# Second pass of the slot-expert stage: subtraction of the peak and exponential split into two column halves, with the semaphore counts between Vector, Scalar, GpSimd and Tensor engines changed to match

A Trainium2 kernel in raw Bass, reviewed for correctness before it was run.

## The reference

~~~python
import numpy as np
import jax
import jax.numpy as jnp
def _softmax(x, axis=-1):
    return jax.nn.softmax(x, axis=axis)
def _gelu(x):
    return jax.nn.gelu(x, approximate=True)
def _silu(x):
    return jax.nn.silu(x)
def _sigmoid(x):
    return jax.nn.sigmoid(x)
def _layernorm(x, axis=-1, eps=1e-05):
    m = jnp.mean(x, axis=axis, keepdims=True)
    v = jnp.var(x, axis=axis, keepdims=True)
    return (x - m) / jnp.sqrt(v + eps)
def _scatter_add(tgt, idx, src, axis=0):
    return tgt.at[idx].add(src)
def _segment_sum(src, seg, n):
    return jax.ops.segment_sum(src, seg, n)
kernel_name = 'mk_seq_preln_d2_jaxref_r8_9247a7'
def setup_inputs(seed: int=0):
    np.random.seed(seed)
    _w = jnp.asarray
    def _L0_attn_setup():
        import jax, jax.numpy as jnp
        import numpy as np
        import math
        EMBED_DIM = 128
        NUM_HEADS = 16
        HEAD_DIM = EMBED_DIM // NUM_HEADS
        def alibi_slopes(num_heads: int) -> np.ndarray:
            def slopes_pow2(n):
                start = 2.0 ** (-2.0 ** (-(math.log2(n) - 3)))
                return [start * start ** i for i in range(n)]
            if math.log2(num_heads).is_integer():
                return np.array(slopes_pow2(num_heads), dtype=np.float32)
            closest = 2 ** math.floor(math.log2(num_heads))
            extra = slopes_pow2(2 * closest)[closest:]
            return np.array(slopes_pow2(closest) + extra[:num_heads - closest], dtype=np.float32)
        key = jax.random.key(seed)
        ks = jax.random.split(key, 9)
        B, S, E = (2, 256, EMBED_DIM)
        scale = 1.0 / math.sqrt(E)
        x = jax.random.normal(ks[0], (B, S, E), dtype=jnp.float32)
        Wq = jax.random.normal(ks[1], (E, E), dtype=jnp.float32) * scale
        Wk = jax.random.normal(ks[2], (E, E), dtype=jnp.float32) * scale
        Wv = jax.random.normal(ks[3], (E, E), dtype=jnp.float32) * scale
        Wo = jax.random.normal(ks[4], (E, E), dtype=jnp.float32) * scale
        bq = jax.random.normal(ks[5], (E,), dtype=jnp.float32) * 0.01
        bk = jax.random.normal(ks[6], (E,), dtype=jnp.float32) * 0.01
        bv = jax.random.normal(ks[7], (E,), dtype=jnp.float32) * 0.01
        bo = jax.random.normal(ks[8], (E,), dtype=jnp.float32) * 0.01
        return {'x': x, 'Wq': Wq, 'bq': bq, 'Wk': Wk, 'bk': bk, 'Wv': Wv, 'bv': bv, 'Wo': Wo, 'bo': bo}
    _L0_attn_in = _L0_attn_setup()
    def _L0_ffn_setup():
        import jax, jax.numpy as jnp
        import numpy as np
        EMBED = 128
        D_FF = 4 * EMBED
        N_EXPERTS = 8
        TOP_K = 2
        B, S = (2, 128)
        key = jax.random.key(seed)
        ks = jax.random.split(key, 10)
        sc_d = 1.0 / np.sqrt(EMBED)
        sc_h = 1.0 / np.sqrt(D_FF)
        return {'inputs': jax.random.normal(ks[0], (B, S, EMBED), jnp.float32), 'rw1': jax.random.normal(ks[1], (EMBED, D_FF), jnp.float32) * sc_d, 'rb1': jnp.zeros((D_FF,), jnp.float32), 'rw2': jax.random.normal(ks[2], (D_FF, N_EXPERTS), jnp.float32) * sc_h, 'rb2': jnp.zeros((N_EXPERTS,), jnp.float32), 'W1': jax.random.normal(ks[3], (N_EXPERTS, EMBED, D_FF), jnp.float32) * sc_d, 'b1': jnp.zeros((N_EXPERTS, D_FF), jnp.float32), 'W2': jax.random.normal(ks[4], (N_EXPERTS, D_FF, EMBED), jnp.float32) * sc_h, 'b2': jnp.zeros((N_EXPERTS, EMBED), jnp.float32)}
    _L0_ffn_in = _L0_ffn_setup()
    def _L1_attn_setup():
        import jax, jax.numpy as jnp
        import numpy as np
        B, N, DIM, H, DH = (2, 256, 128, 16, 64)
        INNER = H * DH
        EPS = 1e-12
        MAX_LOG_SCALE = np.log(1.0 / 0.01)
        key = jax.random.key(seed)
        k1, k2, k3, k4 = jax.random.split(key, 4)
        x = jax.random.normal(k1, (B, N, DIM), dtype=jnp.float32)
        w_qkv = jax.random.normal(k2, (DIM, 3 * INNER), dtype=jnp.float32) * DIM ** (-0.5)
        w_out = jax.random.normal(k3, (INNER, DIM), dtype=jnp.float32) * INNER ** (-0.5)
        b_out = jax.random.normal(k4, (DIM,), dtype=jnp.float32) * 0.01
        logit_scale = jnp.full((H, 1, 1), jnp.log(10.0), dtype=jnp.float32)
        return {'x': x, 'w_qkv': w_qkv, 'w_out': w_out, 'b_out': b_out, 'logit_scale': logit_scale}
    _L1_attn_in = _L1_attn_setup()
    def _L1_ffn_setup():
        import jax, jax.numpy as jnp
        import numpy as np
        T, Z, D_DIM = (8, 256, 128)
        N_EXP, P_SLOT, H = (64, 32, 128)
        LN_EPS = 1e-05
        key = jax.random.key(seed)
        k = jax.random.split(key, 5)
        s = 0.02
        return {'x': jax.random.normal(k[0], (T, Z, D_DIM), dtype=jnp.float32), 'phi_w': jax.random.normal(k[1], (N_EXP * P_SLOT, D_DIM), dtype=jnp.float32) * s, 'phi_b': jax.random.normal(k[2], (N_EXP * P_SLOT,), dtype=jnp.float32) * s, 'expert_w': jax.random.normal(k[3], (N_EXP, D_DIM, H), dtype=jnp.float32) * s, 'expert_b': jax.random.normal(k[4], (N_EXP, H), dtype=jnp.float32) * s}
    _L1_ffn_in = _L1_ffn_setup()
    _d = {'L0_attn_x': _L0_attn_in['x'], 'L0_attn_Wq': _L0_attn_in['Wq'], 'L0_attn_bq': _L0_attn_in['bq'], 'L0_attn_Wk': _L0_attn_in['Wk'], 'L0_attn_bk': _L0_attn_in['bk'], 'L0_attn_Wv': _L0_attn_in['Wv'], 'L0_attn_bv': _L0_attn_in['bv'], 'L0_attn_Wo': _L0_attn_in['Wo'], 'L0_attn_bo': _L0_attn_in['bo'], 'L0_ffn_rw1': _L0_ffn_in['rw1'], 'L0_ffn_rb1': _L0_ffn_in['rb1'], 'L0_ffn_rw2': _L0_ffn_in['rw2'], 'L0_ffn_rb2': _L0_ffn_in['rb2'], 'L0_ffn_W1': _L0_ffn_in['W1'], 'L0_ffn_b1': _L0_ffn_in['b1'], 'L0_ffn_W2': _L0_ffn_in['W2'], 'L0_ffn_b2': _L0_ffn_in['b2'], 'L1_attn_w_qkv': _L1_attn_in['w_qkv'], 'L1_attn_w_out': _L1_attn_in['w_out'], 'L1_attn_b_out': _L1_attn_in['b_out'], 'L1_attn_logit_scale': _L1_attn_in['logit_scale'], 'L1_ffn_phi_w': _L1_ffn_in['phi_w'], 'L1_ffn_phi_b': _L1_ffn_in['phi_b'], 'L1_ffn_expert_w': _L1_ffn_in['expert_w'], 'L1_ffn_expert_b': _L1_ffn_in['expert_b']}
    _x0 = _d['L0_attn_x']
    _d['L0_attn_x'] = jax.random.normal(jax.random.fold_in(jax.random.key(seed), 1), (16, 512, 128), dtype=_x0.dtype)
    del _x0
    return _d
def reference(L0_attn_x, L0_attn_Wq, L0_attn_bq, L0_attn_Wk, L0_attn_bk, L0_attn_Wv, L0_attn_bv, L0_attn_Wo, L0_attn_bo, L0_ffn_rw1, L0_ffn_rb1, L0_ffn_rw2, L0_ffn_rb2, L0_ffn_W1, L0_ffn_b1, L0_ffn_W2, L0_ffn_b2, L1_attn_w_qkv, L1_attn_w_out, L1_attn_b_out, L1_attn_logit_scale, L1_ffn_phi_w, L1_ffn_phi_b, L1_ffn_expert_w, L1_ffn_expert_b):
    def _L0_attn_ref(x, Wq, bq, Wk, bk, Wv, bv, Wo, bo):
        import jax, jax.numpy as jnp
        import numpy as np
        import math
        EMBED_DIM = 128
        NUM_HEADS = 16
        HEAD_DIM = EMBED_DIM // NUM_HEADS
        def alibi_slopes(num_heads: int) -> np.ndarray:
            def slopes_pow2(n):
                start = 2.0 ** (-2.0 ** (-(math.log2(n) - 3)))
                return [start * start ** i for i in range(n)]
            if math.log2(num_heads).is_integer():
                return np.array(slopes_pow2(num_heads), dtype=np.float32)
            closest = 2 ** math.floor(math.log2(num_heads))
            extra = slopes_pow2(2 * closest)[closest:]
            return np.array(slopes_pow2(closest) + extra[:num_heads - closest], dtype=np.float32)
        B, S, E = x.shape
        H, D = (NUM_HEADS, HEAD_DIM)
        q = (x @ Wq.T + bq).reshape(B, S, H, D).transpose(0, 2, 1, 3)
        k = (x @ Wk.T + bk).reshape(B, S, H, D).transpose(0, 2, 1, 3)
        v = (x @ Wv.T + bv).reshape(B, S, H, D).transpose(0, 2, 1, 3)
        slopes = jnp.asarray(alibi_slopes(H))
        pos = jnp.arange(S, dtype=jnp.float32)
        rel = jnp.abs(pos[None, :] - pos[:, None])
        bias = -slopes[:, None, None] * rel[None, :, :]
        scores = jnp.einsum('bhqd,bhkd->bhqk', q, k) / math.sqrt(D)
        scores = scores + bias[None]
        causal = jnp.tril(jnp.ones((S, S), dtype=bool))
        scores = jnp.where(causal[None, None], scores, -jnp.inf)
        probs = jax.nn.softmax(scores, axis=-1)
        out = jnp.einsum('bhqk,bhkd->bhqd', probs, v)
        out = out.transpose(0, 2, 1, 3).reshape(B, S, E)
        return out @ Wo.T + bo
    def _L0_ffn_ref(inputs, rw1, rb1, rw2, rb2, W1, b1, W2, b2):
        import jax, jax.numpy as jnp
        import numpy as np
        EMBED = 128
        D_FF = 4 * EMBED
        N_EXPERTS = 8
        TOP_K = 2
        B, S = (2, 128)
        Bb, Ss, D = inputs.shape
        T = Bb * Ss
        xf = inputs.reshape(T, D)
        score = jax.nn.relu(xf @ rw1 + rb1) @ rw2 + rb2
        _, topi = jax.lax.top_k(score, TOP_K)
        mask = jnp.zeros(score.shape, bool).at[jnp.arange(T)[:, None], topi].set(True)
        gate = jax.nn.softmax(jnp.where(mask, score, -jnp.inf), axis=-1)
        out = jnp.zeros_like(xf)
        for e in range(N_EXPERTS):
            h = jax.nn.relu(xf @ W1[e] + b1[e])
            y = h @ W2[e] + b2[e]
            out = out + gate[:, e:e + 1] * y
        return out.reshape(Bb, Ss, D)
    def _L1_attn_ref(x, w_qkv, w_out, b_out, logit_scale):
        import jax, jax.numpy as jnp
        import numpy as np
        B, N, DIM, H, DH = (2, 256, 128, 16, 64)
        INNER = H * DH
        EPS = 1e-12
        MAX_LOG_SCALE = np.log(1.0 / 0.01)
        b, n, dim = x.shape
        h = logit_scale.shape[0]
        qkv = x @ w_qkv
        q, k, v = jnp.split(qkv, 3, axis=-1)
        split_heads = lambda t: t.reshape(b, n, h, -1).transpose(0, 2, 1, 3)
        q, k, v = (split_heads(q), split_heads(k), split_heads(v))
        qn = q / jnp.maximum(jnp.linalg.norm(q, axis=-1, keepdims=True), EPS)
        kn = k / jnp.maximum(jnp.linalg.norm(k, axis=-1, keepdims=True), EPS)
        scale = jnp.exp(jnp.minimum(logit_scale, MAX_LOG_SCALE))
        cos_dots = jnp.einsum('bhid,bhjd->bhij', qn, kn) * scale
        attn = jax.nn.softmax(cos_dots, axis=-1)
        out = jnp.einsum('bhij,bhjd->bhid', attn, v)
        out = out.transpose(0, 2, 1, 3).reshape(b, n, -1)
        return out @ w_out + b_out
    def _L1_ffn_ref(x, phi_w, phi_b, expert_w, expert_b):
        import jax, jax.numpy as jnp
        import numpy as np
        T, Z, D_DIM = (8, 256, 128)
        N_EXP, P_SLOT, H = (64, 32, 128)
        LN_EPS = 1e-05
        t, z, d = x.shape
        n = expert_w.shape[0]
        p = phi_w.shape[0] // n
        logits = (jnp.einsum('tzd,ed->tze', x, phi_w) + phi_b).reshape(t, z, n, p)
        D = jax.nn.softmax(logits, axis=3)
        C = jax.nn.softmax(logits, axis=2)
        X_tilde = jnp.einsum('tznp,tzd->npd', D, x)
        X_tilde = jnp.clip(X_tilde, -33000.0, 65000.0)
        mu = jnp.mean(X_tilde, axis=-1, keepdims=True)
        var = jnp.mean(jnp.square(X_tilde - mu), axis=-1, keepdims=True)
        X_tilde = (X_tilde - mu) * jax.lax.rsqrt(var + LN_EPS)
        X_tilde = jnp.tanh(X_tilde)
        Y_tilde = jnp.einsum('npd,ndH->npH', X_tilde, expert_w) + expert_b[:, None, :]
        Y = jnp.einsum('tznp,npH->tzH', C, Y_tilde)
        return Y
    x = L0_attn_x
    x = x + _L0_attn_ref(_layernorm(x, axis=-1), L0_attn_Wq, L0_attn_bq, L0_attn_Wk, L0_attn_bk, L0_attn_Wv, L0_attn_bv, L0_attn_Wo, L0_attn_bo)
    x = x + _L0_ffn_ref(_layernorm(x, axis=-1), L0_ffn_rw1, L0_ffn_rb1, L0_ffn_rw2, L0_ffn_rb2, L0_ffn_W1, L0_ffn_b1, L0_ffn_W2, L0_ffn_b2)
    x = x + _L1_attn_ref(_layernorm(x, axis=-1), L1_attn_w_qkv, L1_attn_w_out, L1_attn_b_out, L1_attn_logit_scale)
    x = x + _L1_ffn_ref(_layernorm(x, axis=-1), L1_ffn_phi_w, L1_ffn_phi_b, L1_ffn_expert_w, L1_ffn_expert_b)
    return x
_drawn_inputs = setup_inputs
def setup_inputs(seed=0):
    import zlib
    import numpy as np
    out = dict(_drawn_inputs(seed))
    spreads = {'L0_ffn_rb1': (0.0, 0.1),
     'L0_ffn_rb2': (0.0, 0.1),
     'L0_ffn_b1': (0.0, 0.1),
     'L0_ffn_b2': (0.0, 0.1),
     'L1_attn_logit_scale': (2.3025851249694824, 0.2)}
    factors = {'L0_attn_bq': 4.44,
     'L0_attn_bk': 64.0,
     'L1_attn_b_out': 3.485,
     'L1_ffn_phi_w': 3.264,
     'L1_ffn_phi_b': 30.311}
    for name, (base, spread) in spreads.items():
        noise = np.random.default_rng([zlib.crc32(name.encode()), seed]).standard_normal(out[name].shape)
        drawn = base * np.exp(spread * noise) if base else spread * noise
        out[name] = jnp.asarray(drawn.astype(out[name].dtype))
    for name, factor in factors.items():
        out[name] = (out[name] * factor).astype(out[name].dtype)
    return out
~~~

## The kernel before

This version passed the check below.

Parts that the change does not touch are left out, as marked.

~~~python
import math
from contextlib import ExitStack
import concourse.bass as bass
from concourse import mybir
ALU = mybir.AluOpType
ACT = mybir.ActivationFunctionType
AX = mybir.AxisListType
F32 = mybir.dt.float32
BF16 = mybir.dt.bfloat16
F16 = mybir.dt.float16
F32R = mybir.dt.float32r
P = 128
D = 128
BATCHES = 16
SEQ = 512
TILES = SEQ // P
HEADS = 16
LN_EPS = 1e-5
HD = D // HEADS
PARTS_Q = (0, 0, 0, 1, 1, 2)
PARTS_K = (0, 1, 2, 0, 1, 0)
ROW_ALIBI = len(PARTS_Q) * HD
ROW_MAX = ROW_ALIBI + 3
ROWS = ROW_MAX + 2
ST_AT = {0: 0, 1: 512, 3: 896, 2: 1024}
ST_COLS = 1280
VW = HD + 1
GROUP = 4
GROUPS = HEADS // GROUP
GW = P // GROUP
REPLICAS = len(PARTS_Q) + len(PARTS_K)
WEIGHT_LOADS = 11 + 1 + 4
MAX_HEADS = range(4, 11)
MAX_UNITS = [(qt, h, max(1, 4 // (qt + 1))) for qt in range(TILES) for h in range(0, HEADS, max(1, 4 // (qt + 1)))]
# ... lines 35 to 76 left out
class Memory:
# ... lines 78 to 80 left out
    def sb(self, name, shape, dt=F32):
        return self.ctx.enter_context(self.nc.sbuf_tensor(name, shape, dt))
    def ps(self, name, shape, dt=F32):
        return self.ctx.enter_context(self.nc.psum_tensor(name, shape, dt))
    def sem(self, name):
        self.sems.append(self.nc.alloc_semaphore(name))
# ... lines 87 to 134 left out
def stage_causal_attention(nc, X, ident, x_in, w, c):
    with ExitStack() as ctx:
# ... lines 137 to 154 left out
        parts_dram = nc.dram_tensor("a_parts_dram", [2, P, 3, SEQ], BF16).ap()
# ... lines 156 to 198 left out
        with nc.Block() as block:
# ... lines 200 to 264 left out
            def _(dve):
# ... lines 266 to 285 left out
                def split_shifts(b):
# ... lines 287 to 290 left out
                    nc.vector.tensor_tensor(max_parts[:, :, 1, :], neg_max[:, :, :], max_parts[:, :, 0, :],
                                            ALU.subtract).then_inc(max_parts_ready, 1)
                def keep_values(bb):
                    dve.wait_ge(v_made, bb + 1)
# ... lines 295 to 334 left out
            def _(act):
# ... lines 336 to 353 left out
                def exponentials(bb, h):
# ... lines 355 to 358 left out
                    act.wait_ge(st_a_made, seen + 1)
                    nc.scalar.activation(dst[:, 0:512], ps_st[:, 0:512], ACT.Exp).then_inc(exp_a_done, 1)
                    act.wait_ge(st_b_made, seen + 1)
                    nc.scalar.activation(dst[:, 512:ST_COLS], ps_st[:, 512:ST_COLS], ACT.Exp)\
# ... lines 363 to 527 left out
EXPERTS = 8
FF = 512
FF_TILES = FF // P
UNITS = 1 + EXPERTS
HIDDEN_RING = 3
ACT_TILES = 3
TOP_K = 2
def stage_experts(nc, X, ident, w, c):
    with ExitStack() as ctx:
# ... lines 537 to 581 left out
        ADDS = EXPERTS + 1
# ... lines 583 to 586 left out
        BIAS_AFTER, ROWS_AFTER = 2, 4
        with nc.Block() as block:
# ... lines 589 to 603 left out
            def _(dve):
# ... lines 605 to 612 left out
                def take_gate(b):
# ... lines 614 to 631 left out
                    nc.vector.tensor_tensor(shifted[:, :, :], score[:, :, :],
                                            best[:, :].unsqueeze(2).to_broadcast([P, TILES, EXPERTS]),
                                            ALU.subtract).then_inc(shifted_ready, 1)
                    dve.wait_ge(ties_broken, b + 1)
                    nc.vector.tensor_tensor(above[:, :, :, :], above[:, :, :, :], tied[:, :, :, :], ALU.add)\
# ... lines 637 to 639 left out
                    dve.wait_ge(rank_ready, b + 1)
                    dve.wait_ge(exp_done, b + 1)
                    nc.vector.scalar_tensor_tensor(chosen[:, :, :], rank[:, :, :], TOP_K - 0.5, expd[:, :, :],
                                                   ALU.is_lt, ALU.mult).then_inc(chosen_ready, 1)
# ... lines 644 to 683 left out
                def rows_rest(b):
                    dve.wait_ge(xnT_high_ready, b + 1)
                    nc.vector.tensor_tensor(xnT[1][:, :], ps_rows[:, :], xnT[0][:, :], ALU.subtract).then_inc(xnT_ready, 1)
                ln.run(nc, dve, rows(0), xn, 0)
                rows_rest(0)
                dve.wait_ge(router_loaded, 16 * len(router_loads))
                for u in range(UNITS):
# ... lines 691 to 693 left out
                    dve.wait_ge(w_high_ready, u + 1)
                    nc.vector.tensor_tensor(w1[1][:, u, :], w1_in[:, u, :], w1[0][:, u, :], ALU.subtract).then_inc(w_ready, 1)
                batch(0, False)
                with dve.Fori(1, BATCHES - 1) as b:
# ... lines 698 to 700 left out
            def _(act):
# ... lines 702 to 711 left out
                def batch(b, last):
                    rectify(b, 0)
                    rectify(b, 1)
                    act.wait_ge(shifted_ready, b + 1)
                    nc.scalar.activation(expd[:, :, :], shifted[:, :, :], ACT.Exp).then_inc(exp_done, 1)
                    for u in range(2, UNITS):
                        rectify(b, u)
# ... lines 719 to 801 left out
CHEADS = 16
CHD = 64
CINNER = CHEADS * CHD
PAIR_TILES = CINNER // P
NORM_FLOOR = 1e-12
MAX_SCALE = 100.0
LOG_MAX_SCALE = math.log(MAX_SCALE)
EXP_ROOM = 75.0
BANK_HEADS = 512 // CHD
BANK_PAIRS = 512 // P
RAWS = 4
QK_TILES = 2 * PAIR_TILES
QK_BANKS = 2 * CINNER // 512
V_BANKS = TILES * CINNER // 512
VC = CHD + 1
STEPS = CHEADS
LEAD = 2
UNIT = 256.0
STATISTICS_STEP = 7
NORMALISE_STEP = 9
TURN_STEP = STEPS - LEAD - 1
def stage_cosine_attention(nc, X, ident, w, c):
    with ExitStack() as ctx:
# ... lines 825 to 871 left out
        ROWS_OF = (slice(0, CHD), slice(CHD, P))
        def place(i):
            t, g = i // QK_BANKS, i % QK_BANKS
            is_key, g = g >= QK_BANKS // 2, g % (QK_BANKS // 2)
            return slice(g * BANK_PAIRS, (g + 1) * BANK_PAIRS), slice(t * P, (t + 1) * P), is_key
        def values_piece(front, back, s):
            half = 1 if s < STEPS // 2 else 0
# ... lines 879 to 900 left out
        with nc.Block() as block:
# ... lines 902 to 906 left out
            def _(pool):
# ... lines 908 to 912 left out
                def add_bias(b):
                    pool.wait_ge(ln.ready, b + 1)
                    x = X[:, bass.ds(TILES * b, TILES), :]
                    nc.gpsimd.tensor_tensor(x, x, b_out[:, :].unsqueeze(1).to_broadcast([P, TILES, D]), ALU.add)\
                        .then_inc(bias_added, 1)
                def step(after, b, bb, old, par):
# ... lines 919 to 938 left out
            def _(dve):
                def rows_of(b):
                    return lambda t: X[:, bass.ds(TILES * b + t, 1), :].rearrange("p o d -> p (o d)")
                def step(after, b, bb, old, par):
                    for s in range(STEPS):
# ... lines 944 to 963 left out
                        if after is not None and s == TURN_STEP:
                            low, high = xnT[1 - par][1], xnT[1 - par][0]
                            dve.wait_ge(xnT_high_ready, after + 1)
                            nc.vector.tensor_tensor(low[:, :], ps_front[:, :], high[:, :], ALU.subtract).then_inc(xnT_ready, 1)
                def square_sum(b, i, seen):
                    dve.wait_ge(square_ready, seen + 1)
# ... lines 970 to 975 left out
                def unit_length(b, i):
                    dve.wait_ge(inverse_ready, QK_TILES * b + i + 1)
                    rows = raw[i % RAWS][:, :].rearrange("p (h d) -> p h d", d=CHD)
                    nc.vector.tensor_tensor(rows, rows, inverse[i % 2][:, :].unsqueeze(2).to_broadcast([P, BANK_HEADS, CHD]),
                                            ALU.mult).then_inc(unit_ready, 1)
                def piece_to_sbuf(b, par, i):
# ... lines 982 to 985 left out
                    for odd in range(2):
                        own, other = ROWS_OF[odd], ROWS_OF[1 - odd]
                        low = keys[par][other, pairs, odd, tokens] if is_key else queries_low[par][own, pairs, tokens]
                        last = nc.vector.tensor_tensor(low, whole[own, :, :], high[own, pairs, odd, tokens], ALU.subtract)
                    last.then_inc(qkT_ready, 1)
                    if not is_key:
# ... lines 992 to 1011 left out
                for i, (part, whole) in enumerate(((w_qk, w_qk_in), (w_v, w_v_in))):
                    nc.vector.tensor_copy(part[0][:, :], whole).then_inc(w_high_ready, 1)
                    dve.wait_ge(w_high_ready, i + 1)
                    nc.vector.tensor_tensor(part[1][:, :], whole, part[0][:, :], ALU.subtract).then_inc(w_ready, 1)
                nc.vector.tensor_scalar(log_scale[:, :], log_scale[:, :], LOG_MAX_SCALE, None, ALU.min).then_inc(limited, 1)
                dve.wait_ge(scale_ready, 1)
                nc.vector.tensor_scalar(unit_scale[:, :], scale[:, :], UNIT ** -2, None, ALU.mult).then_inc(shifted, 1)
                nc.vector.tensor_scalar(shift[:, :], scale[:, :], -1.0, EXP_ROOM, ALU.mult, ALU.add).then_inc(shifted, 1)
                dve.wait_ge(shifted, 2)
                nc.vector.tensor_scalar(shift[:, :], shift[:, :], 0.0, None, ALU.min).then_inc(shift_ready, 1)
                pipeline(dve, step)
            @block.scalar
            def _(act):
                act.wait_ge(limited, 1)
                nc.scalar.activation(scale[:, :], log_scale[:, :], ACT.Exp).then_inc(scale_ready, 1)
                act.wait_ge(scale_ready, 1)
                act.wait_ge(shift_ready, 1)
# ... lines 1029 to 1038 left out
                def exponentials(bb, h, half):
                    act.wait_ge(scores_made, 2 * (CHEADS * bb + h) + half + 1)
                    above_zero(act, out_made, CHEADS * bb + h - 1)
                    nc.scalar.activation(probs[h % 2][:, 2 * half:2 * half + 2, :], ps_scores[:, 2 * half:2 * half + 2, :],
                                         ACT.Exp, bias=shift[:, h:h + 1], scale=unit_scale[:, h:h + 1]).then_inc(exp_done, 1)
                def step(after, b, bb, old, par):
                    for s in range(STEPS):
# ... lines 1046 to 1063 left out
                        if values:
# ... lines 1065 to 1068 left out
                            elif bb is not None:
                                act.wait_ge(out_made, CHEADS * bb + CHEADS // 2)
                            heads = slice(half * BANK_HEADS, (half + 1) * BANK_HEADS)
                            nc.scalar.activation(v[:, t, heads, 0:CHD], ps_front[:, :].rearrange("p (h d) -> p h d", d=CHD),
                                                 ACT.Copy).then_inc(v_ready, 1)
# ... lines 1074 to 1078 left out
            def _(pe):
# ... lines 1080 to 1087 left out
                def scores(bb, par, h, half):
                    own, pair, odd = ROWS_OF[h % 2], h // 2, h % 2
                    above_zero(pe, exp_done, 2 * (CHEADS * bb + h) + half - 1)
                    for kt in range(2 * half, 2 * half + 2):
                        key, out = keys[par][:, pair, odd, kt * P:(kt + 1) * P], ps_scores[:, kt, :]
# ... lines 1093 to 1096 left out
                def attend(bb, h):
                    pe.wait_ge(exp_done, 2 * (CHEADS * bb + h + 1))
                    if h % BANK_HEADS == 0:
                        pe.wait_ge(v_ready, V_BANKS * bb + TILES * (h // BANK_HEADS + 1))
# ... lines 1101 to 1197 left out
SEXPERTS = 64
SLOTS = 32
ALL_SLOTS = SEXPERTS * SLOTS
SLOT_TILES = ALL_SLOTS // P
TILE_EXPERTS = P // SLOTS
ROW_TILES = BATCHES * TILES
HALF = ALL_SLOTS // 2
BANK = 512
BANKS = ALL_SLOTS // BANK
BANK_TILES = BANK // P
SLOT_LOW, SLOT_HIGH = -33000.0, 65000.0
def stage_slots(nc, X, ident, w, c, out):
    with ExitStack() as whole:
# ... lines 1211 to 1216 left out
        rowsT = [[sb(f"d_rowsT{i}{n}", [D, P], F32R) for n in ("_high", "_low")] for i in range(3)]
        expd = [sb(f"d_expd{i}", [P, ALL_SLOTS]) for i in range(2)]
        slot_out = sb("d_slot_out", [P, SLOT_TILES, D])
        bias_row, bias_rest = expd[0][0:1, :], expd[1][0:1, :]
        peak = sb("d_peak", [P, 2, SEXPERTS // 2])
        total = sb("d_total", [P, 2, SEXPERTS // 2])
        w_loaded, experts_loaded = sem("d_w_loaded"), sem("d_experts_loaded")
        bias_split, bias_loaded = sem("d_bias_split"), sem("d_bias_loaded")
        ones_ready = sem("d_ones_ready")
        def logits(mm, ps_logits, rows, bank):
            cols = slice(bank * BANK, (bank + 1) * BANK)
            mm(ps_logits[:, cols], rows[0][:, :], phiT[0][:, cols], start=True, stop=False)
            mm(ps_logits[:, cols], rows[0][:, :], phiT[1][:, cols], start=False, stop=False)
            mm(ps_logits[:, cols], rows[1][:, :], phiT[0][:, cols], start=False, stop=False)
            return mm(ps_logits[:, cols], ones[:, :], bias[:, cols], start=False, stop=True)
        def tiles_in_pairs(eng, step, lag):
            for n in range(4):
# ... lines 1234 to 1247 left out
        def rows_rest(pool, sems, n, i):
            high_ready, ready = sems
            pool.wait_ge(high_ready, n + 1)
            nc.gpsimd.tensor_tensor(rowsT[i][1][:, :], xnT[:, bass.ds(P * n, P)], rowsT[i][0][:, :], ALU.subtract)\
                .then_inc(ready, 1)
        def there(n):
            return not isinstance(n, int) or 0 <= n < ROW_TILES
        with ExitStack() as ctx:
            mem = Memory(nc, ctx)
            sb, ps, sem = mem.sb, mem.ps, mem.sem
            xn_all = sb("d_xn_all", [P, ROW_TILES, D])
            expert_w = sb("d_expert_w", [D, SEXPERTS, D])
            expert_b = sb("d_expert_b", [P, SLOT_TILES, D])
            zeros = sb("d_zeros", [P, BANK], BF16)
            slots = sb("d_slots", [P, SLOT_TILES, D])
            expd3 = [*expd, sb("d_expd2", [P, ALL_SLOTS])]
            phiT_in = expd3[2]
            stats = sb("d_slot_stats", [P, SLOT_TILES, 6])
# ... lines 1266 to 1270 left out
            bias_parts = [first_parts[:, 0:ALL_SLOTS], first_parts[:, ALL_SLOTS:2 * ALL_SLOTS],
                          slots[0:1, :, :].rearrange("p s d -> p (s d)").bitcast(BF16)[:, 0:ALL_SLOTS]]
            ps_logits = ps("d_ps_logits", [P, ALL_SLOTS])
            ps_slots = ps("d_ps_slots", [P, SLOT_TILES, D])
            LN_GROUPS = 4
            GROUP_BATCHES = BATCHES // LN_GROUPS
# ... lines 1277 to 1279 left out
            phiT_high_ready, phiT_ready = sem("d_phiT_high_ready"), sem("d_phiT_ready")
            logits_made, peak_ready, shifted, exp_done = (
                sem("d_logits_made"), sem("d_peak_ready"), sem("d_shifted"), sem("d_exp_done"))
            total_ready, inverse_ready, weights_ready, mixed = (
# ... lines 1284 to 1288 left out
            slotsT_made, slotsT_ready, experts_made, slot_out_ready = (
                sem(f"d_{n}") for n in ("slotsT_made", "slotsT_ready", "experts_made", "slot_out_ready"))
            slotsT = expd[0]
            loads = [(phiT_in[:, :], w["phiT"]), (bias_row, w["phi_b"])]
            with nc.Block() as block:
                @block.sync
                def _(sp):
# ... lines 1296 to 1300 left out
                    for j in range(TILE_EXPERTS):
                        src = w["expert_b"].rearrange("(s j) h -> j s h", j=TILE_EXPERTS)[j]
                        sp.dma_start(expert_b[j * SLOTS:(j + 1) * SLOTS, :, :], src.partition_broadcast(SLOTS))\
                            .then_inc(experts_loaded, 16)
                    sp.dma_start(expert_w[:, :, :], w["expert_w"].rearrange("n d h -> d n h")).then_inc(experts_loaded, 16)
                @block.gpsimd
                def _(pool):
# ... lines 1308 to 1313 left out
                    pool.wait_ge(phiT_high_ready, 1)
                    nc.gpsimd.tensor_tensor(phiT[1][:, :], phiT_in[:, :], phiT[0][:, :], ALU.subtract).then_inc(phiT_ready, 1)
                    pool.wait_ge(bias_split, 1)
                    nc.gpsimd.tensor_tensor(bias_rest, bias_row, bias_parts[0], ALU.subtract).then_inc(bias_split, 1)
                    ln.take_rstd(nc, pool, 1)
                    pool.wait_ge(bias_split, 3)
                    nc.gpsimd.tensor_tensor(bias_row, bias_rest, bias_parts[1], ALU.subtract).then_inc(bias_split, 1)
                    for g in range(2, LN_GROUPS):
                        ln.take_rstd(nc, pool, g)
# ... lines 1323 to 1325 left out
                    def step(n, buf):
                        for half in range(2):
                            pool.wait_ge(exp_done, 2 * n + half + 1)
                            pool.wait_ge(inverse_ready, 2 * n + half + 1)
                            e = expd3[buf][:, half * HALF:(half + 1) * HALF].rearrange("p (e s) -> p e s", s=SLOTS)
                            nc.gpsimd.tensor_tensor(e, e, total[:, half, :].unsqueeze(2).to_broadcast([P, SEXPERTS // 2, SLOTS]),
                                                    ALU.mult).then_inc(weights_ready, 1)
                            if half == 0 and there(n + 2 if isinstance(n, int) else n):
# ... lines 1334 to 1340 left out
                def _(dve):
# ... lines 1342 to 1346 left out
                    def shift(n, buf, half):
                        seen = 2 * n + half
                        cols = slice(half * HALF, (half + 1) * HALF)
                        experts = ps_logits[:, cols].rearrange("p (e s) -> p e s", s=SLOTS)
                        dve.wait_ge(logits_made, seen + 1)
                        nc.vector.tensor_reduce(peak[:, half, :], experts, AX.X, ALU.max).then_inc(peak_ready, 1)
                        dve.wait_ge(peak_ready, seen + 1)
                        above_zero(dve, mixed, n - 2)
                        nc.vector.tensor_tensor(expd3[buf][:, cols].rearrange("p (e s) -> p e s", s=SLOTS), experts,
                                                peak[:, half, :].unsqueeze(2).to_broadcast([P, SEXPERTS // 2, SLOTS]),
                                                ALU.subtract).then_inc(shifted, 1)
                    def invert(n, buf, half):
                        seen = 2 * n + half
                        dve.wait_ge(exp_done, seen + 1)
                        above_zero(dve, weights_ready, seen - 1)
                        e = expd3[buf][:, half * HALF:(half + 1) * HALF].rearrange("p (e s) -> p e s", s=SLOTS)
                        nc.vector.tensor_reduce(total[:, half, :], e, AX.X, ALU.add).then_inc(total_ready, 1)
                        dve.wait_ge(total_ready, seen + 1)
# ... lines 1365 to 1385 left out
                    for s in range(SLOT_TILES):
                        last = nc.vector.tensor_scalar(slots[:, s, :], slots[:, s, :], mv[:, s, 0:1], rstd[:, s:s + 1],
                                                       ALU.subtract, ALU.mult)
                    last.then_inc(slot_normed, 1)
                    dve.wait_ge(experts_loaded, 16 * (TILE_EXPERTS + 1))
                    for bank in range(BANKS):
                        tiles = slice(bank * BANK_TILES, (bank + 1) * BANK_TILES)
                        dve.wait_ge(experts_made, bank + 1)
                        last = nc.vector.tensor_tensor(slot_out[:, tiles, :], ps_slots[:, tiles, :], expert_b[:, tiles, :], ALU.add)
                    last.then_inc(slot_out_ready, 1)
                @block.scalar
                def _(act):
# ... lines 1398 to 1400 left out
                    for b in range(BATCHES):
                        act.wait_ge(xnT_made, b + 1)
                        nc.scalar.activation(xnT[:, SEQ * b:SEQ * (b + 1)], ps_logits[:, b % BANKS * BANK:(b % BANKS + 1) * BANK],
                                             ACT.Copy).then_inc(xnT_ready, 1)
                        if b == GROUP_BATCHES - 1:
# ... lines 1406 to 1415 left out
                    def step(n, buf):
                        for half in range(2):
                            cols = slice(half * HALF, (half + 1) * HALF)
                            act.wait_ge(shifted, 2 * n + half + 1)
                            nc.scalar.activation(expd3[buf][:, cols], expd3[buf][:, cols], ACT.Exp).then_inc(exp_done, 1)
                            if half == 0 and there(n + 2 if isinstance(n, int) else n):
                                fetch(n + 2, (buf + 2) % 3)
# ... lines 1423 to 1427 left out
                    act.wait_ge(slotsT_made, 1)
                    nc.scalar.activation(slotsT[:, :], ps_logits[:, :], ACT.Copy).then_inc(slotsT_ready, 1)
                @block.tensor
                def _(pe):
                    mm = nc.tensor.matmul
                    for b in range(BATCHES):
                        pe.wait_ge(ln.ready, b // GROUP_BATCHES + 1)
                        above_zero(pe, xnT_ready, b - BANKS + 1)
                        for t in range(TILES):
                            at = b % BANKS * BANK + t * P
                            last = nc.tensor.transpose(ps_logits[:, at:at + P], xn_all[:, TILES * b + t, :], ident[:, :])
                        last.then_inc(xnT_made, 1)
                    pe.wait_ge(xnT_ready, BATCHES)
# ... lines 1441 to 1450 left out
                    def step(n, buf):
                        m = n - 2
                        for half in range(2):
                            if there(n):
                                pe.wait_ge(rowsT_ready, n + 1)
                                above_zero(pe, shifted, 2 * n + half - 1)
                                logits(mm, ps_logits, rowsT[buf], 2 * half)
                                logits(mm, ps_logits, rowsT[buf], 2 * half + 1).then_inc(logits_made, 1)
                            if there(m if isinstance(n, int) else n):
                                pe.wait_ge(weights_ready, 2 * m + half + 1)
# ... lines 1461 to 1468 left out
                    for s in range(SLOT_TILES):
                        last = nc.tensor.transpose(ps_logits[:, s * P:(s + 1) * P], slots[:, s, :], ident[:, :])
                    last.then_inc(slotsT_made, 1)
                    pe.wait_ge(slotsT_ready, 1)
                    pe.wait_ge(experts_loaded, 16 * (TILE_EXPERTS + 1))
                    for n in range(SEXPERTS):
                        s, j = n // TILE_EXPERTS, n % TILE_EXPERTS
                        last = mm(ps_slots[j * SLOTS:(j + 1) * SLOTS, s, :], slotsT[:, n * SLOTS:(n + 1) * SLOTS],
                                  expert_w[:, n, :], start=True, stop=True)
                        if n % (SEXPERTS // BANKS) == SEXPERTS // BANKS - 1:
                            last.then_inc(experts_made, 1)
        with ExitStack() as ctx:
            mem = Memory(nc, ctx)
            sb, ps, sem = mem.sb, mem.ps, mem.sem
            weights = [sb(f"d_weights{i}", [P, ALL_SLOTS]) for i in range(2)]
            weightsT = [sb(f"d_weightsT{i}", [P, SLOT_TILES, P]) for i in range(2)]
            ps_logits = ps("d_ps_logits2", [P, ALL_SLOTS])
            ps_turn = ps("d_ps_turn", [P, 2, BANK])
            ps_out = ps("d_ps_out", [P, BANK])
            rowsT_high_ready, rowsT_ready, logits_made, peak_ready, shifted, exp_done = (
                sem(f"d2_{n}") for n in ("rowsT_high_ready", "rowsT_ready", "logits_made", "peak_ready", "shifted", "exp_done"))
            total_ready, inverse_ready, weights_ready, turned, weightsT_ready, mixed, added = (
                sem(f"d2_{n}") for n in ("total_ready", "inverse_ready", "weights_ready", "turned", "weightsT_ready", "mixed", "added"))
            stored, half_peak_ready = sem("d2_stored"), sem("d2_half_peak_ready")
            out_view = out.rearrange("b (t p) d -> p (b t) d", p=P)
            with nc.Block() as block:
                @block.sync
                def _(sp):
                    def store(n):
                        sp.wait_ge(added, n + 1)
                        sp.dma_start(out_view[:, bass.ds(n, 1), :], X[:, bass.ds(n, 1), :]).then_inc(stored, 16)
                    store(0)
                    with sp.Fori(1, ROW_TILES) as n:
                        store(n)
                    sp.wait_ge(stored, 16 * ROW_TILES)
                @block.gpsimd
                def _(pool):
                    rest = (rowsT_high_ready, rowsT_ready)
                    rows_rest(pool, rest, 0, 0)
                    rows_rest(pool, rest, 1, 1)
                    def step(n, par):
                        if there(n + 2 if isinstance(n, int) else n):
                            rows_rest(pool, rest, n + 2, par)
                        if there(n):
                            pool.wait_ge(inverse_ready, n + 1)
                            pool.wait_ge(exp_done, n + 1)
                            above_zero(pool, turned, BANKS * (n - 1))
                            nc.gpsimd.tensor_tensor(
                                weights[par][:, :].rearrange("p (e s) -> p e s", s=SLOTS),
                                expd[par][:, :].rearrange("p (e s) -> p e s", s=SLOTS),
                                total[:, 0, :].unsqueeze(1).to_broadcast([P, SEXPERTS, SLOTS]), ALU.mult).then_inc(weights_ready, 1)
                    tiles_in_pairs(pool, step, 0)
                @block.vector
                def _(dve):
                    def half_peak(n, half):
                        dve.wait_ge(logits_made, 2 * n + half + 1)
                        nc.vector.tensor_reduce(peak[:, half, :], ps_logits[:, half * HALF:(half + 1) * HALF]
                                                .rearrange("p (e s) -> p s e", s=SLOTS), AX.X, ALU.max).then_inc(half_peak_ready, 1)
                    def shift(n, par):
                        dve.wait_ge(half_peak_ready, 2 * (n + 1))
                        nc.vector.tensor_tensor(peak[:, 0, :], peak[:, 0, :], peak[:, 1, :], ALU.max).then_inc(peak_ready, 1)
                        dve.wait_ge(peak_ready, n + 1)
                        above_zero(dve, weights_ready, n - 1)
                        nc.vector.tensor_tensor(expd[par][:, :].rearrange("p (e s) -> p e s", s=SLOTS),
                                                ps_logits[:, :].rearrange("p (e s) -> p e s", s=SLOTS),
                                                peak[:, 0, :].unsqueeze(1).to_broadcast([P, SEXPERTS, SLOTS]),
                                                ALU.subtract).then_inc(shifted, 1)
                    def invert(n, par):
                        dve.wait_ge(exp_done, n + 1)
                        above_zero(dve, weights_ready, n)
                        nc.vector.tensor_reduce(total[:, 0, :], expd[par][:, :].rearrange("p (e s) -> p s e", s=SLOTS),
                                                AX.X, ALU.add).then_inc(total_ready, 1)
                        dve.wait_ge(total_ready, n + 1)
                        nc.vector.reciprocal(total[:, 0, :], total[:, 0, :]).then_inc(inverse_ready, 1)
                    def add(n):
                        dve.wait_ge(mixed, n + 1)
                        x = X[:, bass.ds(n, 1), :].rearrange("p o d -> p (o d)")
                        nc.vector.tensor_tensor(x, ps_out[:, 0:D], x, ALU.add).then_inc(added, 1)
                    def step(n, par):
                        if there(n):
                            half_peak(n, 1)
                            shift(n, par)
                        if there(n - 2 if isinstance(n, int) else n):
                            add(n - 2)
                        if there(n + 1 if isinstance(n, int) else n):
                            half_peak(n + 1, 0)
                        if there(n):
                            invert(n, par)
                    half_peak(0, 0)
                    tiles_in_pairs(dve, step, 2)
                @block.scalar
                def _(act):
                    def fetch(n, par):
                        above_zero(act, logits_made, 2 * (n - 1))
                        nc.scalar.activation(rowsT[par][0][:, :], xnT[:, bass.ds(P * n, P)], ACT.Copy).then_inc(rowsT_high_ready, 1)
                    def step(n, par):
                        if there(n):
                            act.wait_ge(shifted, n + 1)
                            nc.scalar.activation(expd[par][:, :], expd[par][:, :], ACT.Exp).then_inc(exp_done, 1)
                        if there(n + 2 if isinstance(n, int) else n):
                            fetch(n + 2, par)
                        if there(n - 1 if isinstance(n, int) else n):
                            for bank in range(BANKS):
                                copy(n - 1, 1 - par, bank)
                    def copy(n, par, bank):
                        act.wait_ge(turned, BANKS * n + bank + 1)
                        above_zero(act, mixed, n - 1)
                        tiles = slice(bank * BANK_TILES, (bank + 1) * BANK_TILES)
                        nc.scalar.activation(weightsT[par][:, tiles, :],
                                             ps_turn[:, bank % 2, :].rearrange("p (s t) -> p s t", t=P), ACT.Copy)\
                            .then_inc(weightsT_ready, 1)
                    fetch(0, 0)
                    fetch(1, 1)
                    tiles_in_pairs(act, step, 1)
                @block.tensor
                def _(pe):
                    mm = nc.tensor.matmul
                    def turn(n, par, bank):
                        above_zero(pe, weightsT_ready, BANKS * n + bank - 1)
                        for j in range(BANK_TILES):
                            s = bank * BANK_TILES + j
                            last = nc.tensor.transpose(ps_turn[:, bank % 2, j * P:(j + 1) * P], weights[par][:, s * P:(s + 1) * P],
                                                       ident[:, :])
                        last.then_inc(turned, 1)
                    def step(n, par):
                        back = there(n - 2 if isinstance(n, int) else n)
                        m = n - 2
                        if there(n):
                            pe.wait_ge(rowsT_ready, n + 1)
                            above_zero(pe, shifted, n)
                        for half in range(2):
                            if there(n):
                                logits(mm, ps_logits, rowsT[par], 2 * half)
                                logits(mm, ps_logits, rowsT[par], 2 * half + 1).then_inc(logits_made, 1)
                            if back and half == 0:
                                pe.wait_ge(weights_ready, m + 1)
                            if back:
                                turn(m, par, 2 * half)
                                turn(m, par, 2 * half + 1)
                        if back:
                            above_zero(pe, added, m)
                            for s in range(SLOT_TILES):
                                if s % BANK_TILES == 0:
                                    pe.wait_ge(weightsT_ready, BANKS * m + s // BANK_TILES + 1)
                                last = mm(ps_out[:, 0:D], weightsT[par][:, s, :], slot_out[:, s, :],
                                          start=(s == 0), stop=(s == SLOT_TILES - 1))
                            last.then_inc(mixed, 1)
                    tiles_in_pairs(pe, step, 2)
def build(nc, x_in, w, c, out):
    with ExitStack() as ctx:
        mem = Memory(nc, ctx)
        X = mem.sb("x_rows", [P, BATCHES * TILES, D])
        ident = mem.sb("ident", [P, P])
        stage_causal_attention(nc, X, ident, x_in, w, c)
        stage_experts(nc, X, ident, w, c)
        stage_cosine_attention(nc, X, ident, w, c)
        stage_slots(nc, X, ident, w, c, out)
def laid_out(a):
    import numpy as np
    bfloat16 = "bfloat16"
    w = {}
    w["wqT"], w["wkT"], w["woT"] = (np.ascontiguousarray(a[f"L0_attn_W{n}"].T) for n in "qko")
    wv = np.zeros((D, HEADS, VW), np.float32)
    wv[:, :, :HD] = a["L0_attn_Wv"].T.reshape(D, HEADS, HD)
    w["wvT"] = wv.reshape(D, HEADS * VW)
    bv = np.ones((HEADS, VW), np.float32)
    bv[:, :HD] = a["L0_attn_bv"].reshape(HEADS, HD)
    w["bv"] = bv.reshape(HEADS * VW)
    w["bq"], w["bk"] = (a[f"L0_attn_b{n}"].reshape(D, 1) for n in "qk")
    w["bo"] = a["L0_attn_bo"].reshape(1, D)
    c = {}
    c["ident"] = np.eye(P, dtype=np.float32)
    c["ident_bf16"] = np.eye(P).astype(bfloat16)
    after = np.triu(np.ones((P, P)), 1)
    c["mask_qk"] = (-1e30 * after).astype(bfloat16)
    c["mask_kq"] = (-1e30 * after.T).astype(bfloat16)
    slopes = np.array([2.0 ** (-(h + 1) / 2) for h in range(HEADS)], np.float32)
    decay = slopes[:, None] * np.arange(SEQ, dtype=np.float32)
# ... lines 1647 to 1655 left out
def kernel(**inputs):
# ... lines 1657 to 1663 left out
    for kind, named in (("x", {"x": a["L0_attn_x"]}), ("w", w), ("c", c)):
        for n, x in named.items():
            x = np.ascontiguousarray(x)
            arrays[f"in_{kind}_{n}"] = x
            aps[kind, n] = nc.dram_tensor(f"in_{kind}_{n}", x.shape, mybir.dt.from_np(x.dtype), kind="ExternalInput").ap()
    out = nc.dram_tensor("out_dram", a["L0_attn_x"].shape, F32, kind="ExternalOutput").ap()
# ... lines 1670 to 1689 left out
~~~

## The change

The second pass computes a softmax over experts for each of 64 row tiles. The change works on `ps_logits` and `expd` in two halves of 1024 columns, so the Scalar engine can start the exponential of the first half while the Vector engine still subtracts the peak from the second. The Tensor engine can also refill the first two PSUM banks for the next tile as soon as that half has been read. `shifted` and `exp_done` now count two per tile, and their waits are rewritten accordingly.

~~~diff
--- before.py
+++ after.py
@@ -1510,9 +1510,9 @@
                         if there(n + 2 if isinstance(n, int) else n):
                             rows_rest(pool, rest, n + 2, par)
                         if there(n):
                             pool.wait_ge(inverse_ready, n + 1)
-                            pool.wait_ge(exp_done, n + 1)
+                            pool.wait_ge(exp_done, 2 * (n + 1))
                             above_zero(pool, turned, BANKS * (n - 1))
                             nc.gpsimd.tensor_tensor(
                                 weights[par][:, :].rearrange("p (e s) -> p e s", s=SLOTS),
                                 expd[par][:, :].rearrange("p (e s) -> p e s", s=SLOTS),
@@ -1528,14 +1528,16 @@
                         dve.wait_ge(half_peak_ready, 2 * (n + 1))
                         nc.vector.tensor_tensor(peak[:, 0, :], peak[:, 0, :], peak[:, 1, :], ALU.max).then_inc(peak_ready, 1)
                         dve.wait_ge(peak_ready, n + 1)
                         above_zero(dve, weights_ready, n - 1)
-                        nc.vector.tensor_tensor(expd[par][:, :].rearrange("p (e s) -> p e s", s=SLOTS),
-                                                ps_logits[:, :].rearrange("p (e s) -> p e s", s=SLOTS),
-                                                peak[:, 0, :].unsqueeze(1).to_broadcast([P, SEXPERTS, SLOTS]),
-                                                ALU.subtract).then_inc(shifted, 1)
+                        for half in range(2):
+                            cols = slice(half * HALF, (half + 1) * HALF)
+                            nc.vector.tensor_tensor(expd[par][:, cols].rearrange("p (e s) -> p e s", s=SLOTS),
+                                                    ps_logits[:, cols].rearrange("p (e s) -> p e s", s=SLOTS),
+                                                    peak[:, 0, :].unsqueeze(1).to_broadcast([P, SEXPERTS // 2, SLOTS]),
+                                                    ALU.subtract).then_inc(shifted, 1)
                     def invert(n, par):
-                        dve.wait_ge(exp_done, n + 1)
+                        dve.wait_ge(exp_done, 2 * (n + 1))
                         above_zero(dve, weights_ready, n)
                         nc.vector.tensor_reduce(total[:, 0, :], expd[par][:, :].rearrange("p (e s) -> p s e", s=SLOTS),
                                                 AX.X, ALU.add).then_inc(total_ready, 1)
                         dve.wait_ge(total_ready, n + 1)
@@ -1562,10 +1564,12 @@
                         above_zero(act, logits_made, 2 * (n - 1))
                         nc.scalar.activation(rowsT[par][0][:, :], xnT[:, bass.ds(P * n, P)], ACT.Copy).then_inc(rowsT_high_ready, 1)
                     def step(n, par):
                         if there(n):
-                            act.wait_ge(shifted, n + 1)
-                            nc.scalar.activation(expd[par][:, :], expd[par][:, :], ACT.Exp).then_inc(exp_done, 1)
+                            for half in range(2):
+                                cols = slice(half * HALF, (half + 1) * HALF)
+                                act.wait_ge(shifted, 2 * n + half + 1)
+                                nc.scalar.activation(expd[par][:, cols], expd[par][:, cols], ACT.Exp).then_inc(exp_done, 1)
                         if there(n + 2 if isinstance(n, int) else n):
                             fetch(n + 2, par)
                         if there(n - 1 if isinstance(n, int) else n):
                             for bank in range(BANKS):
@@ -1594,11 +1598,11 @@
                         back = there(n - 2 if isinstance(n, int) else n)
                         m = n - 2
                         if there(n):
                             pe.wait_ge(rowsT_ready, n + 1)
-                            above_zero(pe, shifted, n)
                         for half in range(2):
                             if there(n):
+                                above_zero(pe, shifted, 2 * n + half - 1)
                                 logits(mm, ps_logits, rowsT[par], 2 * half)
                                 logits(mm, ps_logits, rowsT[par], 2 * half + 1).then_inc(logits_made, 1)
                             if back and half == 0:
                                 pe.wait_ge(weights_ready, m + 1)
~~~

## The check

The check is the build for the chip, then a run in the instruction-level simulator with its race detector on. The run must end, and the outputs must be finite and agree with the reference within bounds. The ways it can end:

A. it passes
B. a data race: two accesses to the same memory (SBUF, PSUM or DRAM) that nothing orders, a PSUM bank conflict among them
C. a semaphore race: a wait that different increments can meet, or an increment or clear that is not ordered with a wait and can change what the wait sees
D. deadlock or hang: instructions wait on each other for ever, whether the build finds the cycle, the simulator stops, or the run times out
E. NaN or inf turns up in an output or on the way
F. wrong values: finite, but they differ from the reference by more than the check allows
G. a read of memory that was never written or still holds another tile's data, or an access out of bounds
H. the build refuses the kernel: no space, an operand or instruction that the hardware rules do not allow, or a check of the builder such as low-precision accumulation
I. the chip stops the program with an error

## The review, before the run

**Counts.** `shifted` rises by 2 per tile, only from the Vector engine. ACT waits `2 * n + half + 1`, so tile 0 needs 1 then 2, and tile 63 needs 127 then 128, which is the final total. `exp_done` rises by 2 per tile, only from ACT. Pool and `invert` both wait `2 * (n + 1)`, meaning both halves. The whole second pass is visible and no old `n + 1` wait on either semaphore is left. Each semaphore has one incrementing engine working in order, so no wait can be met by a foreign increment.

**`ps_logits` (PE writes, DVE reads).** `HALF` is 1024 fp32, exactly two 2 KiB banks. PE waits `above_zero(pe, shifted, 2 * n + half - 1)`. Half 0 of tile n needs 2n-1, the first subtraction of tile n-1; half 1 needs 2n, the second. Both `half_peak` reads precede either subtraction through `half_peak_ready`. PE on banks 0-1 while DVE reads banks 2-3 is no bank conflict.

**`expd[par]`.** DVE writes a half, ACT exponentiates that half in place, and DVE and Pool read it after both increments. Concurrent DVE and ACT accesses fall on disjoint columns. Reuse two tiles later is held by `above_zero(dve, weights_ready, n - 1)`, and Pool reaches that increment only after `inverse_ready`, so `invert` has also read.

**`rowsT`, `weights`, `weightsT`, `ps_turn`, `ps_out`, `total`.** Their waits are unchanged. `fetch(n + 2)` still waits `logits_made` at 2(n+1), which is all of tile n.

**Deadlock.** PE's wait for the second subtraction now comes after two turns of tile n-2. Those turns need `weights_ready` n-1, hence `invert(n-2)`. That follows `half_peak(n-1, 0)`, which needs only logits from PE's previous step. The second subtraction of tile n-1 needs `weights_ready` n-2 and logits already made. There is no cycle, and the first and last tiles use the same `there` guards as before.

**Shapes and numerics.** A half holds 32 experts by 32 slots. `peak[:, 0, :]` is [P, 32], broadcast to `[P, SEXPERTS // 2, SLOTS]`. The same combined peak is subtracted in both halves, so the values are unchanged. Each half of `expd` is written before any read of that half.

**Least trusted place: `peak[:, 0, :]`.** `half_peak(n + 1, 0)` overwrites it while the second subtraction of tile n is its last reader. Previously `logits_made` for tile n+1 implied that the complete subtraction of tile n was done. Now the value 2n+3 implies only `shifted >= 2n+1`, the first half. No semaphore therefore reports that the second subtraction has finished before the new reduce writes.

Both instructions are on the Vector engine, in program order, as read then write. The Trainium skill's page "VectorE: DVE Perf Modes" says the next operation does not start until the pipe empties, and the hazard it measures is a same-engine read after write. A later write cannot overtake the earlier instruction's reads. The kernel's own-engine waits shown here, such as `peak_ready`, `half_peak_ready` and `total_ready`, guard reads after writes.

This is safe if the race detector accepts engine order for a write after a read. If it demands a semaphore for every same-engine conflict, it reports a race here at tile 0 to tile 1. `add` does not close the gap: its `mixed` wait concerns an older tile, and tile 0 has no `add` at all.

The in-place maximum is covered. The next write of `peak[:, 1, :]` comes after the DVE's own wait on `peak_ready`.

Chances: A 0.58, B 0.35, C 0.01, D 0.02, E 0.01, F 0.01, G 0.01, H 0.01, I 0.00.
Forecast: A

## The result

The version failed with a data race.

~~~text
RaceCondition: Single-core race (core 0)
WRITE(d_peak) without proper synchronization with prior op READ(d_peak) which is DVE instruction #7000, but this WRITE is only synchronized with DVE instructions through #6999.
Prior Instruction I-19825 : DVE TensorTensor out=[dt.float32@d_expd0_set+1024:[[2048, 128], [1, 1024]]] in=[dt.float32@d_ps_logits2_set+1024:[[2048, 128], [1, 1024]], dt.float32@d_peak_set:[[64, 128], [0, 32], [1, 32]]] op=AluOpType.subtract  update:S[d2_shifted]++1
Current Instruction I-19827 : DVE TensorReduce wait:S[d2_logits_made]>=3 out=[dt.float32@d_peak_set:[[64, 128], [1, 32]]] in=[dt.float32@d_ps_logits2_set:[[2048, 128], [1, 32], [32, 32]]] op=AluOpType.max axis=AxisListType.X  update:S[d2_half_peak_ready]++1
~~~

## The repair

A later version passed the same check. Against the failing version:

~~~diff
--- before.py
+++ after.py
@@ -1474,18 +1474,19 @@
                     for n in range(SEXPERTS):
                         s, j = n // TILE_EXPERTS, n % TILE_EXPERTS
                         last = mm(ps_slots[j * SLOTS:(j + 1) * SLOTS, s, :], slotsT[:, n * SLOTS:(n + 1) * SLOTS],
                                   expert_w[:, n, :], start=True, stop=True)
                         if n % (SEXPERTS // BANKS) == SEXPERTS // BANKS - 1:
                             last.then_inc(experts_made, 1)
         with ExitStack() as ctx:
             mem = Memory(nc, ctx)
             sb, ps, sem = mem.sb, mem.ps, mem.sem
+            largest = sb("d_largest", [P, SLOTS])
             weights = [sb(f"d_weights{i}", [P, ALL_SLOTS]) for i in range(2)]
             weightsT = [sb(f"d_weightsT{i}", [P, SLOT_TILES, P]) for i in range(2)]
             ps_logits = ps("d_ps_logits2", [P, ALL_SLOTS])
             ps_turn = ps("d_ps_turn", [P, 2, BANK])
             ps_out = ps("d_ps_out", [P, BANK])
             rowsT_high_ready, rowsT_ready, logits_made, peak_ready, shifted, exp_done = (
                 sem(f"d2_{n}") for n in ("rowsT_high_ready", "rowsT_ready", "logits_made", "peak_ready", "shifted", "exp_done"))
             total_ready, inverse_ready, weights_ready, turned, weightsT_ready, mixed, added = (
                 sem(f"d2_{n}") for n in ("total_ready", "inverse_ready", "weights_ready", "turned", "weightsT_ready", "mixed", "added"))
@@ -1520,26 +1521,26 @@
                     tiles_in_pairs(pool, step, 0)
                 @block.vector
                 def _(dve):
                     def half_peak(n, half):
                         dve.wait_ge(logits_made, 2 * n + half + 1)
                         nc.vector.tensor_reduce(peak[:, half, :], ps_logits[:, half * HALF:(half + 1) * HALF]
                                                 .rearrange("p (e s) -> p s e", s=SLOTS), AX.X, ALU.max).then_inc(half_peak_ready, 1)
                     def shift(n, par):
                         dve.wait_ge(half_peak_ready, 2 * (n + 1))
-                        nc.vector.tensor_tensor(peak[:, 0, :], peak[:, 0, :], peak[:, 1, :], ALU.max).then_inc(peak_ready, 1)
+                        nc.vector.tensor_tensor(largest[:, :], peak[:, 0, :], peak[:, 1, :], ALU.max).then_inc(peak_ready, 1)
                         dve.wait_ge(peak_ready, n + 1)
                         above_zero(dve, weights_ready, n - 1)
                         for half in range(2):
                             cols = slice(half * HALF, (half + 1) * HALF)
                             nc.vector.tensor_tensor(expd[par][:, cols].rearrange("p (e s) -> p e s", s=SLOTS),
                                                     ps_logits[:, cols].rearrange("p (e s) -> p e s", s=SLOTS),
-                                                    peak[:, 0, :].unsqueeze(1).to_broadcast([P, SEXPERTS // 2, SLOTS]),
+                                                    largest[:, :].unsqueeze(1).to_broadcast([P, SEXPERTS // 2, SLOTS]),
                                                     ALU.subtract).then_inc(shifted, 1)
                     def invert(n, par):
                         dve.wait_ge(exp_done, 2 * (n + 1))
                         above_zero(dve, weights_ready, n)
                         nc.vector.tensor_reduce(total[:, 0, :], expd[par][:, :].rearrange("p (e s) -> p s e", s=SLOTS),
                                                 AX.X, ALU.add).then_inc(total_ready, 1)
                         dve.wait_ge(total_ready, n + 1)
                         nc.vector.reciprocal(total[:, 0, :], total[:, 0, :]).then_inc(inverse_ready, 1)
                     def add(n):
~~~

## Which parts matter

Each of these was run through the same check:

- only the part of the repair at lines 1483 to 1483 (from `weights = [sb(f"d_weights{i}", [P, ALL_SLOTS]) for i in range(2)]`) of the failing version: failed with a data race, as before
- the repair without its part at lines 1529 to 1529 (from `nc.vector.tensor_tensor(peak[:, 0, :], peak[:, 0, :], peak[:, 1, :], A`) of the failing version: read memory that it had not written, or went out of bounds ("RuntimeError: Attempt to read data for sbuf tensor d_largest (id: 164) accessed memory that's potentially conflicting with /   - d_xn_all (line 82, ")
- the repair without its part at lines 1536 to 1536 (from `peak[:, 0, :].unsqueeze(1).to_broadcast([P, SEXPERTS // 2, SLOTS]),`) of the failing version: failed with a data race, as before

## Why

The fault lies in the reuse of `peak[:, 0, :]` in the second pass. `shift` stores the combined maximum there. Both halves of the new loop read it, through `peak[:, 0, :].unsqueeze(1).to_broadcast([P, SEXPERTS // 2, SLOTS])`. Later in the same step, `half_peak(n + 1, 0)` overwrites it.

The order of events for the first tiles is as follows.

- In the step of tile 0, `shift` issues two subtractions. They raise `shifted` to 1 and then 2. Tile 0 has no `add`, so `half_peak(1, 0)` comes next.
- Its wait is `dve.wait_ge(logits_made, 2 * n + half + 1)` with n = 1 and half = 0, which is 3. The message shows `wait:S[d2_logits_made]>=3`.
- `logits_made` reaches 3 when the Tensor engine finishes the first half of tile 1. Before that half it waits `above_zero(pe, shifted, 2 * n + half - 1)`, which is `shifted` at 1. Only the first subtraction is needed for that.
- The second subtraction raises `shifted` to 2. The Tensor engine waits for 2 only before the second half of tile 1, which gives `logits_made` 4.

The path from semaphore to semaphore therefore reaches the reduce from the first subtraction and not from the second. This is the tool's statement that the write is ordered "through #6999" while the read is #7000. The prior instruction's output, `d_expd0_set+1024`, and its input, `d_ps_logits2_set+1024`, mark it as the second half.

Before the change, `above_zero(pe, shifted, n)` waited for one subtraction over all columns. A `logits_made` of 3 then also proved that every read of the combined peak had finished. Splitting the increment removed that second guarantee.

The first pass uses the same expression, `2 * n + half - 1`, safely. There each half has its own `peak[:, half, :]`. The reduce at `seen` follows logits that waited for exactly the last reader of that slot. In the second pass one slot serves both halves, so its last reader is one count later.

The repair gives the combined maximum its own tensor, `largest`. The last reader of `peak[:, 0, :]` is then the maximum. The Vector engine already waits for it with `dve.wait_ge(peak_ready, n + 1)` before any later reduce.

`largest` is ordered too. The maximum of tile n+1 follows `half_peak(n + 1, 1)`, which waits for `logits_made` at 2n+4. The Tensor engine gives that only after `shifted` at 2n+2, both subtractions of tile n. The conflict is removed and the check is not merely silenced, and the earlier refill of the first two banks remains.

The runs of parts agree.

- The allocation alone failed with the same kind of race.
- Without the change to the subtraction's operand, the race remained, because the subtractions still read `peak[:, 0, :]`.
- Without the change to the maximum's output, `largest` was never written, and the run stopped on a read of `d_largest`.

The output and operand changes are needed together, and the allocation provides their tensor. The repair leaves the `exp_done` waits, the column slices and the exponential loop as they are. A wait in the Vector engine on `shifted` at `2 * (n + 1)` before `half_peak(n + 1, 0)` should also restore the order (not run).

## On a chip

Nothing shown settles it: no chip run is given, and both instructions sit in program order on one engine. The Trainium skill's "VectorE: DVE Perf Modes" measures stale data for a read after a write with no semaphore, and gives no measurement of a write after a read. Harm would need the reduce to write its first result before the subtraction had read its last peak value, which neither that page nor the code shows to happen.

## The review in hindsight

The review found the exact place, `peak[:, 0, :]`, the two instructions, the count that falls short (`shifted >= 2n+1`) and the tiles, and gave B 0.35. It then chose A on the step "A later write cannot overtake the earlier instruction's reads."

The choice of A, as the review itself said, depended on the race detector taking engine order as proof for a write after a read. No printed line showed it doing so. The page cited for it also says that the gap is not a data-visibility fence and that a next operation that is not held starts earlier; the review left both out.

The code pointed the other way. In the version that passed, every shown reuse of `peak` had a semaphore path from its last reader. The old `above_zero(pe, shifted, n)` gave one for slot 0, the wait on `peak_ready` gave one for slot 1, and in the first pass `2 * n + half - 1` counts exactly the last reader of `peak[:, half, :]`. The new code was the only shown place where `peak` relied on program order alone, and the review had itself established that no semaphore covered it.

The checks of counts, banks, `expd` and deadlock were not contradicted by any run.

## What to carry to other kernels

When one instruction is split and its semaphore is raised once per piece, list every buffer that the old single count protected, including those on the engine that raises it. A wait loosened for one buffer can drop an order that another buffer got indirectly through a second engine. Where both pieces read one shared value, the next write of that value must be ordered after the read of the last piece, not only of the first. In this run the race detector did not accept program order on the Vector engine as ordering a write after a read.
